# adaLN transformer block with attention and a top-two mixture-of-experts feed-forward

A Trainium2 kernel in raw Bass, and a series of changes to it. Each change is traced through the code, then its result is given.

The kernel normalises and modulates each batch, runs attention with queries and keys split into bf16 parts, adds the gated projection, and then applies a routed feed-forward. `over_batches` runs a software pipeline over the batches: one body scores and exponentiates batch `b`, projects batch `b + 1` and finishes the output of batch `b - 1`, with the small tasks sharing the PSUM bank `misc`. The residual `x1`, the input `h2T` and the routing weights `combT` of every batch are copied by DMA into `x1_all`, `h2T_all` and `combT_all`, and a second loop runs the experts from these, reusing `probs` as scratch. All five engines run their own queues, ordered by counting semaphores whose thresholds, setup aside, grow with the batch index. `combT_ready` starts at one through a bare increment on the scalar engine and then gains one for every evacuation of `combT`.

## The inputs

The reference program's inputs, by name, type and shape:

~~~text
L0_attn_x: float32 [8, 512, 128]
L0_attn_w_qkv: float32 [128, 384]
L0_attn_w_out: float32 [128, 128]
L0_ffn_w_router: float32 [128, 8]
L0_ffn_w_gate: float32 [8, 128, 176]
L0_ffn_w_up: float32 [8, 128, 176]
L0_ffn_w_down: float32 [8, 176, 128]
L0_c: float32 [8, 128]
L0_wmod: float32 [128, 768]
~~~

## The kernel

This version passes the check below. Parts that the changes do not touch are left out, as marked.

~~~python
from contextlib import ExitStack
import concourse.bass as bass
from concourse import mybir
F32 = mybir.dt.float32
BF16 = mybir.dt.bfloat16
ALU = mybir.AluOpType
ACT = mybir.ActivationFunctionType
AX = mybir.AxisListType
def adaln_block(nc, x, w_qkv, w_out, w_router, w_gate, w_up, w_down, c, wmod, out):
    B, N, C = x.shape
    E, _, HID = w_gate.shape
    H = 16
    DH = C // H
    P = 128
    CH = N // P
    G = 4
    NG = H // G
    SLOTS = NG * CH
    AHEAD = SLOTS // 2
    PAIRS = H // 2
    NJ = wmod.shape[1] // C
    SA, CA, GA, SB, CB, GB = range(NJ)
    KT = E * HID // P
    KQ = 6 * DH
    KM = KQ + 3
    VW = 32
    INV_SCALE = float(C) ** -0.5
    LN_EPS, TOPK_EPS, GATE_MIN = 1e-5, 1e-20, 0.25
    Q_PARTS = (0, 0, 0, 1, 1, 2)
    K_PARTS = (0, 1, 2, 0, 1, 0)
    STACKS = 2 * 2 * len(Q_PARTS)
    TASKS = {
# ... lines 33 to 36 left out
    PROJECT = ("xT", "q", "k", "v")
    OUTPUT = ("o0", "o1", "o2", "o3", "attnT", "proj", "x1T", "router", "combT")
    BEFORE = PROJECT + ("max0",)
    def tasks(first, last):
        names = [TASKS[k] for k in sorted(TASKS)]
        names = [n for n in names if not (first and n in OUTPUT)]
        return [n for n in names if not (last and n in PROJECT + ("max0",))]
    SETUP_USES = 4
    def misc_use(b, first, last, name):
        if first is None:
            return SETUP_USES + BEFORE.index(name)
        base = SETUP_USES + len(BEFORE)
        if not first:
            base = base + len(tasks(True, False)) + (b - 1) * len(tasks(False, False))
        return base + tasks(first, last).index(name)
    def tail_use(n):
        return SETUP_USES + len(BEFORE) + len(tasks(True, False)) + (B - 2) * len(tasks(False, False)) \
            + len(tasks(False, True)) + n
    TAIL = OUTPUT
    ctx = ExitStack()
    with ctx:
        def sb(name, shape, dt=F32):
            return ctx.enter_context(nc.sbuf_tensor(name, shape, dt))
        def sem(name):
            return ctx.enter_context(nc.semaphore(name))
        def dram(name, shape, dt):
            return nc.dram_tensor(name, shape, dt, kind="Internal").ap()
# ... lines 64 to 101 left out
        negmax_T = sb("negmax_T", [G * 3 * CH, P], BF16)
        probs = [sb(f"probs{i}", [P, G, N]) for i in range(2)]
        oT = [sb(f"oT{i}", [P, NG, N]) for i in range(2)]
        sums_inv = sb("sums_inv", [P, CH, H])
# ... lines 106 to 128 left out
        r_picked = sb("r_picked", [P, CH, E])
        comb = sb("comb", [P, CH, E])
        comb_rest = sb("comb_rest", [P, CH, E])
        comb_parts = sb("comb_parts", [P, CH, 3, E], BF16)
        combT = sb("combT", [3 * E, N], BF16)
        x1_all = sb("x1_all", [P, B, CH, C])
        h2T_all = sb("h2T_all", [C, B, N])
        combT_all = sb("combT_all", [3 * E, B, N], BF16)
        ga_tmp = probs[0][:].rearrange("p g (j c) -> p (g j) c", c=C).rearrange("p (i b) c -> p i b c", i=2)
        cT_rep = probs[1][:, 0:2, :].rearrange("p g (j c) -> p (g j) c", c=C)
        gate_act = [probs[0][:, i, :] for i in range(2)]
        gated = [probs[i][:, 3, :] for i in range(2)]
        yT = probs[0][:, 2, :]
        hidden = [probs[1][:, i, :] for i in range(2)]
        result = probs[1][:, 2, :]
        def bank(name, n=1):
            return ctx.enter_context(nc.psum_tensor(name, [P, n, N], F32))
        s_row = [bank(f"s_row{i}") for i in range(2)]
        s_col = [bank(f"s_col{i}", 2) for i in range(2)]
        o_acc = bank("o_acc")
        misc = bank("misc")
        misc_f = misc[:, 0, :]
        misc_16 = misc[:, 0, :].bitcast(BF16)
        g_ps = [s_row[0][:, 0, :], s_row[1][:, 0, :]]
        u_ps = [s_col[0][:, 0, :], s_col[0][:, 1, :]]
        c_ps = [s_col[1][:, 0, :], s_col[1][:, 1, :]]
        y_ps = o_acc[:, 0, :]
        t_ps = misc_f
        names = """
            c_loaded wqkv_loaded wo_loaded wr_loaded wmod_loaded wg_loaded wu_loaded wd_loaded
            ident_zeroed ident_ready ident16_ready half_ready sel_ones sel_cut sel_made sel_loaded consts_ready
            c_silu cT_ready rep_ready mod_raw ga_raw mod_step mod_ready
            x_loaded ln1_bn ln1_mv ln1_ve ln1_rstd xn_ready
# ... lines 162 to 166 left out
            r_max_ready r_logit_ready r_exp_ready r_sum_ready r_inv_ready r_score_ready r_sorted_ready
            r_top_ready r_without_ready r_den_ready r_den_inv_ready comb_step comb_split combT_ready combT_kept
            gate_ready up_ready comb_ready gate_acted gated_ready hidden_ready down_done yT_ready
            y_back result_ready result_stored waited
        """.split()
        s = {n: sem(n) for n in names}
        block = ctx.enter_context(nc.Block())
        def over_batches(eng, body):
            body(0, 0, True, False)
            with eng.Fori(0, (B - 2) // 2) as i:
                body(2 * i + 1, 1, False, False)
                body(2 * i + 2, 0, False, False)
            body(B - 1, 1, False, True)
        def group(b, n):
            return NG * b + n
        @block.sync
        def _(sp):
# ... lines 184 to 195 left out
            def load_x(b):
                sp.wait_ge(s["xn_ready"], b)
                sp.sem_inc(s["waited"])
                sp.dma_start(x_in[:], x[bass.ds(b, 1)].rearrange("o (k p) c -> p (o k) c", p=P)).then_inc(s["x_loaded"], 16)
            def stack(b, par):
                sp.wait_ge(s["q_split"], 2 * (b + 1))
                sp.wait_ge(s["k_split"], 2 * (b + 1))
                sp.dma_start(q_scr.rearrange("t r n -> r t n"), q_parts[:]).then_inc(s["parts_stored"], 16)
                sp.dma_start(k_scr.rearrange("t r n -> r t n"), k_parts[:]).then_inc(s["parts_stored"], 16)
                sp.wait_ge(s["parts_stored"], 32 * (b + 1))
                for stack_sb, scr, parts in ((q_stack[par], q_scr, Q_PARTS), (k_stack[par], k_scr, K_PARTS)):
                    for i, part in enumerate(parts):
                        rows = scr[part].rearrange("(r a d) n -> a d r n", a=2, d=DH)
                        for a in range(2):
                            at = 64 * a + DH * i
                            sp.dma_start(stack_sb[at:at + DH, :, :], rows[a]).then_inc(s["stacked"], 16)
                sp.wait_ge(s["stacked"], 16 * STACKS * (b + 1))
            def place_max(b, par, n):
                sp.wait_ge(s["maxT_ready"], group(b, n) + 1)
                sp.dma_start(max_scr, negmax_T[:]).then_inc(s["max_stored"], 16)
                sp.wait_ge(s["max_stored"], 16 * (group(b, n) + 1))
                rows = max_scr.rearrange("(r a s k) q -> a s r (k q)", r=2, a=2, s=3)
                for a in range(2):
                    sp.dma_start(q_stack[par][64 * a + KQ:64 * a + KM, 2 * n:2 * n + 2, :], rows[a]).then_inc(s["max_loaded"], 16)
                sp.wait_ge(s["max_loaded"], 32 * (group(b, n) + 1))
            def load_res(b):
                sp.wait_ge(s["x1_ready"], b)
                sp.sem_inc(s["waited"])
                sp.dma_start(x_res[:], x[bass.ds(b, 1)].rearrange("o (k p) c -> p (o k) c", p=P)).then_inc(s["x_res_loaded"], 16)
            def keep_x1(b):
                sp.wait_ge(s["x1_ready"], b + 1)
                sp.sem_inc(s["waited"])
                sp.dma_start(x1_all[:, bass.ds(b, 1), :, :], x1[:].rearrange("p (o k) c -> p o k c", o=1)).then_inc(s["x1_kept"], 16)
            def keep_h2T(b):
                sp.wait_ge(s["h2T_ready"], b + 1)
                sp.sem_inc(s["waited"])
                sp.dma_start(h2T_all[:, bass.ds(b, 1), :], h2T[:].rearrange("p (o n) -> p o n", o=1)).then_inc(s["h2T_kept"], 16)
            def keep_combT(b):
                sp.wait_ge(s["combT_ready"], b + 2)
                sp.sem_inc(s["waited"])
                sp.dma_start(combT_all[:, bass.ds(b, 1), :], combT[:].rearrange("p (o n) -> p o n", o=1)).then_inc(s["combT_kept"], 16)
            stack(0, 0)
            place_max(0, 0, 0)
            def body(b, par, first, last):
                if not last:
                    load_x(b + 1)
                place_max(b, par, 1)
                if not last:
                    stack(b + 1, 1 - par)
                if not first:
# ... lines 246 to 252 left out
                if not last:
                    place_max(b + 1, 1 - par, 0)
                if not first:
                    keep_combT(b - 1)
            over_batches(sp, body)
            load_res(B - 1)
            keep_x1(B - 1)
            keep_h2T(B - 1)
            keep_combT(B - 1)
            with sp.Fori(0, B) as b:
                sp.wait_ge(s["result_ready"], b + 1)
                sp.sem_inc(s["waited"])
                sp.dma_start(out[bass.ds(b, 1)].rearrange("o (k p) c -> p (o k) c", p=P),
                             result.rearrange("p (k c) -> p k c", c=C)).then_inc(s["result_stored"], 16)
            sp.wait_ge(s["result_stored"], 16 * B)
        @block.gpsimd
        def _(pool):
            nc.gpsimd.memset(ident[:], 0.0).then_inc(s["ident_zeroed"], 1)
            pool.wait_ge(s["ident_zeroed"], 1)
            nc.gpsimd.affine_select(out=ident[:], in_=ident[:], compare_op=ALU.not_equal, fill=1.0, base=0,
                                    pattern=[[-1, P]], channel_multiplier=1).then_inc(s["ident_ready"], 1)
            nc.gpsimd.memset(neg_half[:], -0.5).then_inc(s["half_ready"], 1)
            nc.gpsimd.memset(sel_e[:], 1.0).then_inc(s["sel_ones"], 1)
            pool.wait_ge(s["sel_ones"], 1)
            nc.gpsimd.affine_select(out=sel_e[:], in_=sel_e[:], compare_op=ALU.is_ge, fill=0.0, base=0,
                                    pattern=[[1, E * HID]], channel_multiplier=-HID).then_inc(s["sel_cut"], 1)
            pool.wait_ge(s["sel_cut"], 1)
            nc.gpsimd.affine_select(out=sel_e[:], in_=sel_e[:], compare_op=ALU.is_ge, fill=0.0, base=HID - 1,
                                    pattern=[[-1, E * HID]], channel_multiplier=HID).then_inc(s["sel_made"], 1)
            pool.wait_ge(s["ident_ready"], 1)
            nc.gpsimd.tensor_copy(ident16[:], ident[:]).then_inc(s["ident16_ready"], 1)
            pool.wait_ge(s["half_ready"], 1)
            def rstd(b, mv, ve, out_sb, ln):
                pool.wait_ge(s[f"{ln}_mv"], b + 1)
                pool.sem_inc(s["waited"])
                nc.gpsimd.tensor_scalar(ve[:], mv[:, :, 1], LN_EPS, None, ALU.add).then_inc(s[f"{ln}_ve"], 1)
                pool.wait_ge(s[f"{ln}_ve"], b + 1)
                nc.gpsimd.tensor_tensor(out_sb[:], ve[:], neg_half[:], ALU.pow).then_inc(s[f"{ln}_rstd"], 1)
            def split_rest(b, parts, rest, given, done):
                pool.wait_ge(s[given], b + 1)
                pool.sem_inc(s["waited"])
                nc.gpsimd.tensor_copy(parts[:, 1, :], rest[:]).then_inc(s[done], 1)
                pool.wait_ge(s[done], 2 * b + 1)
                nc.gpsimd.tensor_tensor(parts[:, 2, :], rest[:], parts[:, 1, :], ALU.subtract).then_inc(s[done], 1)
            def split_max(b, n):
                k = group(b, n)
                m = negmax[n % 2]
                pool.wait_ge(s["row_max"], G * CH * (k + 1))
                if not (isinstance(b, int) and b == 0 and n == 0):
                    pool.wait_ge(s["maxT_ready"], k)
                pool.sem_inc(s["waited"])
                nc.gpsimd.tensor_copy(negmax_parts[:, :, 0, :], m[:]).then_inc(s["max_split"], 1)
                pool.wait_ge(s["max_split"], 4 * k + 1)
                nc.gpsimd.tensor_tensor(negmax_rest[:], m[:], negmax_parts[:, :, 0, :], ALU.subtract).then_inc(s["max_split"], 1)
                pool.wait_ge(s["max_split"], 4 * k + 2)
                pool.sem_inc(s["waited"])
                nc.gpsimd.tensor_copy(negmax_parts[:, :, 1, :], negmax_rest[:]).then_inc(s["max_split"], 1)
                pool.wait_ge(s["max_split"], 4 * k + 3)
                nc.gpsimd.tensor_tensor(negmax_parts[:, :, 2, :], negmax_rest[:], negmax_parts[:, :, 1, :], ALU.subtract).then_inc(s["max_split"], 1)
            def fold_ga(b):
                if not (isinstance(b, int) and b == 0):
                    pool.wait_ge(s["x1_ready"], b)
                nc.gpsimd.tensor_tensor(wo_ga[:], wo_sb[:], ga_rows[:, bass.ds(b, 1), :].rearrange("p o c -> p (o c)"), ALU.mult).then_inc(s["wo_ga_ready"], 1)
            def score(b):
                pool.wait_ge(s["r_inv_ready"], b + 1)
                nc.gpsimd.tensor_tensor(r_score[:, :, 0:E], r_exp[:], r_inv[:].unsqueeze(2).to_broadcast([P, CH, E]), ALU.mult).then_inc(s["r_score_ready"], 1)
            def denominator(b):
                pool.wait_ge(s["r_sorted_ready"], b + 1)
                nc.gpsimd.tensor_tensor(r_den[:], r_sorted[:, :, 0], r_sorted[:, :, 1], ALU.add).then_inc(s["r_den_ready"], 1)
                pool.wait_ge(s["r_den_ready"], 2 * b + 1)
                pool.sem_inc(s["waited"])
                nc.gpsimd.tensor_scalar(r_den_eps[:], r_den[:], TOPK_EPS, None, ALU.add).then_inc(s["r_den_ready"], 1)
            def combine(b):
                pool.wait_ge(s["r_without_ready"], b + 1)
                nc.gpsimd.tensor_tensor(r_picked[:], r_score[:, :, 0:E], r_without[:, :, 0:E], ALU.subtract).then_inc(s["comb_step"], 1)
                pool.wait_ge(s["comb_step"], 2 * b + 1)
                pool.wait_ge(s["r_den_inv_ready"], b + 1)
                nc.gpsimd.tensor_tensor(comb[:], r_picked[:], r_den_inv[:].unsqueeze(2).to_broadcast([P, CH, E]), ALU.mult).then_inc(s["comb_step"], 1)
                pool.wait_ge(s["comb_step"], 2 * b + 2)
                if not (isinstance(b, int) and b == 0):
                    pool.wait_ge(s["combT_ready"], b + 1)
                pool.sem_inc(s["waited"])
                nc.gpsimd.tensor_copy(comb_parts[:, :, 0, :], comb[:]).then_inc(s["comb_split"], 1)
                pool.wait_ge(s["comb_split"], 4 * b + 1)
                nc.gpsimd.tensor_tensor(comb_rest[:], comb[:], comb_parts[:, :, 0, :], ALU.subtract).then_inc(s["comb_split"], 1)
                pool.wait_ge(s["comb_split"], 4 * b + 2)
                pool.sem_inc(s["waited"])
                nc.gpsimd.tensor_copy(comb_parts[:, :, 1, :], comb_rest[:]).then_inc(s["comb_split"], 1)
                pool.wait_ge(s["comb_split"], 4 * b + 3)
                nc.gpsimd.tensor_tensor(comb_parts[:, :, 2, :], comb_rest[:], comb_parts[:, :, 1, :], ALU.subtract).then_inc(s["comb_split"], 1)
            def project(b):
                if not (isinstance(b, int) and b == 0):
                    pool.wait_ge(s["parts_stored"], 32 * b)
                split_rest(b, q_parts, q_rest, "q_rest_ready", "q_split")
                split_rest(b, k_parts, k_rest, "k_rest_ready", "k_split")
            rstd(0, mv1, ve1, rstd1, "ln1")
            project(0)
            split_max(0, 0)
# ... lines 351 to 376 left out
        def _(act):
            act.wait_ge(s["c_loaded"], 16)
            nc.scalar.activation(c_act[:], c_sb[:], ACT.Silu).then_inc(s["c_silu"], 1)
            def exp(b, t, pp):
                unit = 2 * (SLOTS * b + t) + pp
                act.wait_ge(s["col_ready"], unit + 1)
                if pp == 0 and not (isinstance(b, int) and b == 0 and t < 2):
                    act.wait_ge(s["pv_done"], SLOTS * b + t - 1)
                nc.scalar.activation(probs[t % 2][:, 2 * pp:2 * pp + 2, :], s_col[pp][:], ACT.Exp,
                                     scale=INV_SCALE).then_inc(s["exp_done"], 1)
            def save_o(b, par, n):
                act.wait_ge(s["pv_done"], SLOTS * b + CH * (n + 1))
                nc.scalar.activation(oT[par][:, n, :], o_acc[:, 0, :], ACT.Copy).then_inc(s["o_saved"], 1)
            def evacuate(use, b, par, name):
                if name == "xT":
                    act.wait_ge(s["misc_full"], use + 1)
                    nc.scalar.activation(hT[:], misc_f, ACT.Identity, scale=mod[:, CA, bass.ds(b, 1)],
                                         bias=mod[:, SA, bass.ds(b, 1)]).then_inc(s["hT_ready"], 1)
                elif name == "q":
                    act.wait_ge(s["misc_full"], use + 1)
                    if not (isinstance(b, int) and b == 0):
                        act.wait_ge(s["parts_stored"], 32 * b)
                    nc.scalar.activation(q_parts[:, 0, :], misc_f, ACT.Copy).then_inc(s["q_high"], 1)
                elif name == "k":
                    act.wait_ge(s["misc_full"], use + 1)
                    if not (isinstance(b, int) and b == 0):
                        act.wait_ge(s["parts_stored"], 32 * b)
                    nc.scalar.activation(k_parts[:, 0, :], misc_f, ACT.Copy).then_inc(s["k_high"], 1)
                elif name == "v":
                    act.wait_ge(s["misc_full"], use + 1)
                    nc.scalar.activation(v_aug[par][:, :, :, 0:DH], misc_f.rearrange("p (k h d) -> p k h d", k=CH, h=H),
                                         ACT.Copy).then_inc(s["v_ready"], 1)
                elif name.startswith("max"):
                    act.wait_ge(s["misc_full"], use + 1)
                    k = group(b, int(name[3:]))
                    if not (isinstance(b, int) and b == 0 and name == "max0"):
                        act.wait_ge(s["max_stored"], 16 * k)
                    nc.scalar.activation(negmax_T[:], misc_16[0:G * 3 * CH, 0:P], ACT.Copy).then_inc(s["maxT_ready"], 1)
                elif name == "attnT":
                    act.wait_ge(s["misc_full"], use + 1)
                    nc.scalar.activation(attnT[:], misc_f, ACT.Copy).then_inc(s["attnT_ready"], 1)
                elif name == "x1T":
                    act.wait_ge(s["misc_full"], use + 1)
                    if not (isinstance(b, int) and b == 0):
                        act.wait_ge(s["h2T_kept"], 16 * b)
                    nc.scalar.activation(h2T[:], misc_f, ACT.Identity, scale=mod[:, CB, bass.ds(b, 1)],
                                         bias=mod[:, SB, bass.ds(b, 1)]).then_inc(s["h2T_ready"], 1)
                elif name == "router":
                    act.wait_ge(s["r_logit_ready"], b + 1)
                    nc.scalar.activation(r_exp[:], r_logit[:], ACT.Exp).then_inc(s["r_exp_ready"], 1)
                elif name == "combT":
                    act.wait_ge(s["misc_full"], use + 1)
                    if not (isinstance(b, int) and b == 0):
                        act.wait_ge(s["combT_kept"], 16 * b)
                    nc.scalar.activation(combT[:], misc_16[0:3 * E, 0:N], ACT.Copy).then_inc(s["combT_ready"], 1)
            act.sem_inc(s["combT_ready"])
            act.wait_ge(s["mod_ready"], 2)
            for name in BEFORE:
                evacuate(misc_use(0, None, None, name), 0, 0, name)
            def body(b, par, first, last):
                for t in range(SLOTS):
                    for half in range(2):
                        exp(b, t, half)
                        if half == 0 and t % CH == 1 and not (first and t == 1):
                            if t == 1:
                                save_o(b - 1, 1 - par, NG - 1)
                            else:
                                save_o(b, par, t // CH - 1)
                        name = TASKS.get((t, half))
                        if name in tasks(first, last):
                            of = b + 1 if name in PROJECT + ("max0",) else b - 1 if name in OUTPUT else b
                            evacuate(misc_use(b, first, last, name), of, 1 - par if of is not b else par, name)
            over_batches(act, body)
            save_o(B - 1, 1, NG - 1)
            for n, name in enumerate(TAIL):
                evacuate(tail_use(n), B - 1, 1, name)
            def scale_y(b):
                act.wait_ge(s["down_done"], KT * (b + 1))
                if not (isinstance(b, int) and b == 0):
                    act.wait_ge(s["y_back"], b)
                nc.scalar.activation(yT, y_ps, ACT.Copy, scale=mod[:, GB, bass.ds(b, 1)]).then_inc(s["yT_ready"], 1)
            def block_body(b, first):
                for k in range(KT):
                    act.wait_ge(s["gate_ready"], KT * b + k + 1)
                    if not (first and k < 2):
                        act.wait_ge(s["gated_ready"], KT * b + k - 1)
                    nc.scalar.activation(gate_act[k % 2], g_ps[k % 2], ACT.Silu).then_inc(s["gate_acted"], 1)
                scale_y(b)
            block_body(0, True)
            with act.Fori(1, B) as b:
                block_body(b, False)
        @block.vector
        def _(dve):
# ... lines 470 to 472 left out
            for i in range(2):
                nc.vector.memset(v_aug[i][:, :, :, DH], 1.0)
                nc.vector.memset(k_stack[i][32:64, :, :], 1.0)
                nc.vector.memset(k_stack[i][96:128, :, :], 1.0)
            nc.vector.memset(r_score[:, :, E:2 * E], -5.0)
            nc.vector.memset(r_top[:], -5.0).then_inc(s["consts_ready"], 1)
            def stats(b, src, bn, mv, ln):
                for k in range(CH):
                    last = nc.vector.bn_stats(bn[:, k, :], src[:, k, :])
                last.then_inc(s[f"{ln}_bn"], 1)
                dve.wait_ge(s[f"{ln}_bn"], b + 1)
                dve.sem_inc(s["waited"])
                for k in range(CH):
                    last = nc.vector.bn_aggr(mv[:, k, :], bn[:, k, :])
                last.then_inc(s[f"{ln}_mv"], 1)
            def normalise(b, src, mv, rstd, out_sb, ln, ready):
                dve.wait_ge(s[f"{ln}_rstd"], b + 1)
                for k in range(CH):
                    last = nc.vector.tensor_scalar(out_sb[:, k, :], src[:, k, :], mv[:, k, 0:1], rstd[:, k:k + 1],
                                                   ALU.subtract, ALU.mult)
                last.then_inc(s[ready], 1)
            def ln1_stats(b):
                dve.wait_ge(s["x_loaded"], 16 * (b + 1))
                stats(b, x_in, bn1, mv1, "ln1")
            def ln1_apply(b):
                normalise(b, x_in, mv1, rstd1, xn, "ln1", "xn_ready")
# ... lines 499 to 506 left out
            def evacuate(use, b, par, name):
                if name == "q":
                    dve.wait_ge(s["q_high"], b + 1)
                    if not (isinstance(b, int) and b == 0):
                        dve.wait_ge(s["q_split"], 2 * b)
                    nc.vector.tensor_tensor(q_rest[:], misc_f, q_parts[:, 0, :], ALU.subtract).then_inc(s["q_rest_ready"], 1)
                elif name == "k":
                    dve.wait_ge(s["k_high"], b + 1)
                    if not (isinstance(b, int) and b == 0):
                        dve.wait_ge(s["k_split"], 2 * b)
                    nc.vector.tensor_tensor(k_rest[:], misc_f, k_parts[:, 0, :], ALU.subtract).then_inc(s["k_rest_ready"], 1)
                elif name in ("o0", "o1", "o2", "o3"):
                    k = int(name[1])
                    dve.wait_ge(s["misc_full"], use + 1)
                    o = misc_f.rearrange("p (h w) -> p h w", w=VW)
                    nc.vector.reciprocal(sums_inv[:, k, :], o[:, :, DH]).then_inc(s["sums_ready"], 1)
                    dve.wait_ge(s["sums_ready"], CH * b + k + 1)
                    nc.vector.tensor_tensor(attn[:, k, :].rearrange("p (h d) -> p h d", h=H), o[:, :, 0:DH],
                                            sums_inv[:, k, :].unsqueeze(2).to_broadcast([P, H, DH]), ALU.mult).then_inc(s["attn_ready"], 1)
                elif name == "proj":
                    dve.wait_ge(s["misc_full"], use + 1)
                    dve.wait_ge(s["x_res_loaded"], 16 * (b + 1))
                    if not (isinstance(b, int) and b == 0):
                        dve.wait_ge(s["x1_kept"], 16 * b)
                    nc.vector.tensor_tensor(x1[:].rearrange("p k c -> p (k c)"), misc_f,
                                            x_res[:].rearrange("p k c -> p (k c)"), ALU.add).then_inc(s["x1_ready"], 1)
                elif name == "router":
                    logits = misc_f[:, 0:CH * E].rearrange("p (k e) -> p k e", e=E)
                    dve.wait_ge(s["misc_full"], use + 1)
                    nc.vector.tensor_reduce(r_max[:], logits, AX.X, ALU.max).then_inc(s["r_max_ready"], 1)
                    dve.wait_ge(s["r_max_ready"], b + 1)
                    nc.vector.tensor_tensor(r_logit[:], logits, r_max[:].unsqueeze(2).to_broadcast([P, CH, E]),
                                            ALU.subtract).then_inc(s["r_logit_ready"], 1)
            def ln2_stats(b):
                dve.wait_ge(s["x1_ready"], b + 1)
                stats(b, x1, bn2, mv2, "ln2")
            def ln2_apply(b):
                normalise(b, x1, mv2, rstd2, x1n, "ln2", "x1n_ready")
            def softmax_sum(b):
                dve.wait_ge(s["r_exp_ready"], b + 1)
                nc.vector.tensor_reduce(r_sum[:], r_exp[:], AX.X, ALU.add).then_inc(s["r_sum_ready"], 1)
                dve.wait_ge(s["r_sum_ready"], b + 1)
                nc.vector.reciprocal(r_inv[:], r_sum[:]).then_inc(s["r_inv_ready"], 1)
            def pick(b):
                dve.wait_ge(s["r_score_ready"], b + 1)
                dve.sem_inc(s["waited"])
                for k in range(CH):
                    last = nc.vector.max(r_sorted[:, k, :], r_score[:, k, 0:E])
                last.then_inc(s["r_sorted_ready"], 1)
                dve.wait_ge(s["r_sorted_ready"], b + 1)
                nc.vector.tensor_copy(r_top[:, :, 0:2], r_sorted[:, :, 0:2]).then_inc(s["r_top_ready"], 1)
                dve.wait_ge(s["r_top_ready"], b + 1)
                dve.sem_inc(s["waited"])
                for k in range(CH):
                    last = nc.vector.match_replace(r_without[:, k, :], r_top[:, k, :], r_score[:, k, :], 0.0)
                last.then_inc(s["r_without_ready"], 1)
            def denominator(b):
                dve.wait_ge(s["r_den_ready"], 2 * (b + 1))
                nc.vector.reciprocal(r_den_inv[:], r_den_eps[:]).then_inc(s["r_den_inv_ready"], 1)
            dve.wait_ge(s["misc_full"], 1)
            nc.vector.tensor_copy(cT[:], misc_f[:, 0:B]).then_inc(s["cT_ready"], 1)
            dve.wait_ge(s["cT_ready"], 1)
            nc.vector.tensor_copy(cT_rep, cT[:].unsqueeze(2).to_broadcast([C, B, P])).then_inc(s["rep_ready"], 1)
            dve.wait_ge(s["misc_full"], 2)
# ... lines 571 to 579 left out
            for i, (g, twice, size) in enumerate((
                    (mod[:, GB, :], mod_tmp[:, 0, :], mod_tmp[:, 1, :]),
                    (ga_rows[:].rearrange(flat), ga_tmp[:, 0].rearrange(flat), ga_tmp[:, 1].rearrange(flat)))):
                nc.vector.tensor_scalar(twice, g, 0.0, 2.0, ALU.is_ge, ALU.mult).then_inc(s["mod_step"], 1)
                dve.wait_ge(s["mod_step"], 3 * i + 1)
                nc.vector.scalar_tensor_tensor(out=size, in0=twice, scalar=-1.0, in1=g, op0=ALU.add, op1=ALU.mult).then_inc(s["mod_step"], 1)
                dve.wait_ge(s["mod_step"], 3 * i + 2)
                nc.vector.tensor_scalar(size, size, GATE_MIN, None, ALU.max).then_inc(s["mod_step"], 1)
                dve.wait_ge(s["mod_step"], 3 * i + 3)
                nc.vector.scalar_tensor_tensor(out=g, in0=twice, scalar=-1.0, in1=size, op0=ALU.add, op1=ALU.mult).then_inc(s["mod_ready"], 1)
            ln1_stats(0)
            ln1_apply(0)
# ... lines 592 to 637 left out
            def store_block(b, first):
                dve.wait_ge(s["y_back"], b + 1)
                if not first:
                    dve.wait_ge(s["result_stored"], 16 * b)
                nc.vector.tensor_tensor(result, t_ps,
                                        x1_all[:, bass.ds(b, 1), :, :].rearrange("p o k c -> p (o k c)"),
                                        ALU.add).then_inc(s["result_ready"], 1)
            def block_body(b, first):
                for k in range(KT):
                    i = KT * b + k
                    dve.wait_ge(s["gate_acted"], i + 1)
                    dve.wait_ge(s["up_ready"], i + 1)
                    nc.vector.tensor_tensor(gated[k % 2], gate_act[k % 2], u_ps[k % 2], ALU.mult).then_inc(s["gated_ready"], 1)
                    dve.wait_ge(s["gated_ready"], i + 1)
                    dve.wait_ge(s["comb_ready"], i + 1)
                    if not (first and k < 2):
                        dve.wait_ge(s["down_done"], i - 1)
                    nc.vector.tensor_tensor(hidden[k % 2], gated[k % 2], c_ps[k % 2], ALU.mult).then_inc(s["hidden_ready"], 1)
                    if k == 2 and not first:
                        store_block(b - 1, False)
            dve.wait_ge(s["x1_kept"], 16 * B)
            block_body(0, True)
            with dve.Fori(1, B) as b:
                block_body(b, False)
            store_block(B - 1, False)
        @block.tensor
        def _(pe):
            pe.wait_ge(s["c_silu"], 1)
            pe.wait_ge(s["ident_ready"], 1)
# ... lines 667 to 680 left out
            def free(b, name):
                if name == "xT":
                    pe.wait_ge(s["hT_ready"], b + 1)
                elif name == "q":
                    pe.wait_ge(s["q_rest_ready"], b + 1)
                elif name == "k":
                    pe.wait_ge(s["k_rest_ready"], b + 1)
                elif name == "v":
                    pe.wait_ge(s["v_ready"], b + 1)
                elif name.startswith("max"):
                    pe.wait_ge(s["maxT_ready"], group(b, int(name[3:])) + 1)
                elif name in ("o0", "o1", "o2", "o3"):
                    pe.wait_ge(s["attn_ready"], CH * b + int(name[1]) + 1)
                elif name == "attnT":
                    pe.wait_ge(s["attnT_ready"], b + 1)
                elif name == "proj":
                    pe.wait_ge(s["x1_ready"], b + 1)
                elif name == "x1T":
                    pe.wait_ge(s["h2T_ready"], b + 1)
                elif name == "router":
                    pe.wait_ge(s["r_logit_ready"], b + 1)
                elif name == "combT":
                    pe.wait_ge(s["combT_ready"], b + 2)
            def task(b, par, name):
                if name == "xT":
                    pe.wait_ge(s["xn_ready"], b + 1)
                    for k in range(CH):
                        last = nc.tensor.transpose(misc_f[:, P * k:P * (k + 1)], xn[:, k, :], ident[:])
                elif name == "q":
                    pe.wait_ge(s["wqkv_loaded"], 16)
                    last = nc.tensor.matmul(misc_f, wqkv_sb[:, 0:C], hT[:], start=True, stop=True)
                elif name == "k":
                    last = nc.tensor.matmul(misc_f, wqkv_sb[:, C:2 * C], hT[:], start=True, stop=True)
                elif name == "v":
                    for k in range(CH):
                        last = nc.tensor.matmul(misc_f[:, C * k:C * (k + 1)], hT[:, P * k:P * (k + 1)], wqkv_sb[:, 2 * C:3 * C],
                                                start=True, stop=True)
                elif name.startswith("max"):
                    pe.wait_ge(s["max_split"], 4 * (group(b, int(name[3:])) + 1))
                    pe.sem_inc(s["waited"])
                    last = nc.tensor.transpose(misc_16[0:G * 3 * CH, 0:P], negmax_parts[:].rearrange("p g s k -> p (g s k)"), ident16[:])
                elif name in ("o0", "o1", "o2", "o3"):
                    k = int(name[1])
                    for n in range(NG):
                        last = nc.tensor.transpose(misc_f[:, P * n:P * (n + 1)], oT[par][:, n, P * k:P * (k + 1)], ident[:])
                elif name == "attnT":
                    for k in range(CH):
                        last = nc.tensor.transpose(misc_f[:, P * k:P * (k + 1)], attn[:, k, :], ident[:])
                elif name == "proj":
                    pe.wait_ge(s["wo_ga_ready"], b + 1)
                    for k in range(CH):
                        last = nc.tensor.matmul(misc_f[:, C * k:C * (k + 1)], attnT[:, P * k:P * (k + 1)], wo_ga[:], start=True, stop=True)
                elif name == "x1T":
                    pe.wait_ge(s["x1n_ready"], b + 1)
                    for k in range(CH):
                        last = nc.tensor.transpose(misc_f[:, P * k:P * (k + 1)], x1n[:, k, :], ident[:])
                elif name == "router":
                    pe.wait_ge(s["wr_loaded"], 16)
                    for k in range(CH):
                        last = nc.tensor.matmul(misc_f[:, E * k:E * (k + 1)], h2T[:, P * k:P * (k + 1)], wr_sb[:], start=True, stop=True)
                elif name == "combT":
                    pe.wait_ge(s["comb_split"], 4 * (b + 1))
                    for k in range(CH):
                        last = nc.tensor.transpose(misc_16[0:3 * E, P * k:P * (k + 1)], comb_parts[:, k, :, :].rearrange("p s e -> p (s e)"), ident16[:])
                last.then_inc(s["misc_full"], 1)
# ... lines 746 to 768 left out
            def weigh(b, par, t):
# ... lines 770 to 773 left out
                for j in range(G):
                    last = nc.tensor.matmul(o_acc[VW * j:VW * (j + 1), 0, :], v_aug[par][:, kc, G * n + j, :],
                                            probs[t % 2][:, j, :], start=(kc == 0), stop=(kc == CH - 1))
                last.then_inc(s["pv_done"], 1)
            pe.wait_ge(s["consts_ready"], 3)
# ... lines 779 to 788 left out
            def owner(b, name):
                return b + 1 if name in PROJECT + ("max0",) else b - 1 if name in OUTPUT else b
            def body(b, par, first, last):
                mine = tasks(first, last)
                before = None
                for t in range(SLOTS):
                    for half in range(2):
# ... lines 796 to 803 left out
                                weigh(b, par, t - 1)
                            elif not first:
                                weigh(b - 1, 1 - par, SLOTS - 1)
                        name = TASKS.get((t, half))
                        if name in mine:
                            if before is not None:
                                free(owner(b, before), before)
                            elif first:
                                free(0, "max0")
                            else:
                                free(b, "max0")
                                pe.wait_ge(s["combT_ready"], b)
                            of = owner(b, name)
                            task(of, par if of is b else 1 - par, name)
                            before = name
            over_batches(pe, body)
            weigh(B - 1, 1, SLOTS - 1)
            pe.wait_ge(s["o_saved"], NG * B)
            before = "combT"
            for i, name in enumerate(TAIL):
                free(B - 2 if i == 0 else B - 1, before)
                task(B - 1, 1, name)
                before = name
# ... lines 827 to 833 left out
            def down(b, k):
                pe.wait_ge(s["hidden_ready"], KT * b + k + 1)
                if k == 0 and not (isinstance(b, int) and b == 0):
                    pe.wait_ge(s["yT_ready"], b)
                nc.tensor.matmul(y_ps, wd_sb[:, k, :], hidden[k % 2], start=(k == 0), stop=(k == KT - 1)).then_inc(s["down_done"], 1)
            def block_body(b, first):
                h = h2T_all[:, bass.ds(b, 1), :].rearrange("p o n -> p (o n)")
                cw = combT_all[:, bass.ds(b, 1), :].rearrange("p o n -> p (o n)")
                for k in range(KT):
                    i = KT * b + k
                    if not (first and k < 2):
                        pe.wait_ge(s["gate_acted"], i - 1)
                    nc.tensor.matmul(g_ps[k % 2], wg_sb[:, P * k:P * (k + 1)], h, start=True, stop=True).then_inc(s["gate_ready"], 1)
                    if not (first and k < 2):
                        pe.wait_ge(s["gated_ready"], i - 1)
                    nc.tensor.matmul(u_ps[k % 2], wu_sb[:, P * k:P * (k + 1)], h, start=True, stop=True).then_inc(s["up_ready"], 1)
                    if not (first and k < 2):
                        pe.wait_ge(s["hidden_ready"], i - 1)
                        pe.sem_inc(s["waited"])
                    nc.tensor.matmul(c_ps[k % 2], sel[:, P * k:P * (k + 1)], cw, start=True, stop=True).then_inc(s["comb_ready"], 1)
                    if k == 1 and not first:
                        back(b - 1)
                    if k > 0:
                        down(b, k - 1)
                down(b, KT - 1)
            def back(b):
                pe.wait_ge(s["yT_ready"], b + 1)
                if not (isinstance(b, int) and b == 0):
                    pe.wait_ge(s["result_ready"], b)
                for k in range(CH):
                    last = nc.tensor.transpose(t_ps[:, P * k:P * (k + 1)], yT[:, P * k:P * (k + 1)], ident[:])
                last.then_inc(s["y_back"], 1)
            block_body(0, True)
# ... lines 867 to 869 left out
_INS = ['L0_attn_x', 'L0_attn_w_qkv', 'L0_attn_w_out', 'L0_ffn_w_router', 'L0_ffn_w_gate', 'L0_ffn_w_up', 'L0_ffn_w_down', 'L0_c', 'L0_wmod']
def kernel(**inputs):
# ... lines 872 to 876 left out
    for name in _INS:
        a = np.ascontiguousarray(inputs[name])
        arrays[f"in_{name}"] = a
        args.append(nc.dram_tensor(f"in_{name}", a.shape, mybir.dt.from_np(a.dtype), kind="ExternalInput").ap())
    out = nc.dram_tensor("out", inputs["L0_attn_x"].shape, F32, kind="ExternalOutput").ap()
# ... lines 882 to 884 left out
~~~

## The check

Each version is built for the chip and then run in the instruction-level simulator with its race detector on. The run must end, and the outputs must be finite and agree with the reference within bounds. A version can fail by a data race (a PSUM bank conflict among them), a semaphore race, a deadlock, NaN or inf, wrong values, a read of memory that it has not written, or a refusal by the build. The simulator fills memory that was never written with NaN and refuses most reads of bytes that still belong to an earlier tile.

## Change 1, to the kernel above

~~~diff
--- before.py
+++ after.py
@@ -137,8 +137,8 @@
         ga_tmp = probs[0][:].rearrange("p g (j c) -> p (g j) c", c=C).rearrange("p (i b) c -> p i b c", i=2)
         cT_rep = probs[1][:, 0:2, :].rearrange("p g (j c) -> p (g j) c", c=C)
         gate_act = [probs[0][:, i, :] for i in range(2)]
-        gated = [probs[i][:, 3, :] for i in range(2)]
-        yT = probs[0][:, 2, :]
+        gated = probs[0][:, 2, :]
+        yT = probs[0][:, 3, :]
         hidden = [probs[1][:, i, :] for i in range(2)]
         result = probs[1][:, 2, :]
         def bank(name, n=1):
@@ -231,7 +231,7 @@
                 sp.sem_inc(s["waited"])
                 sp.dma_start(h2T_all[:, bass.ds(b, 1), :], h2T[:].rearrange("p (o n) -> p o n", o=1)).then_inc(s["h2T_kept"], 16)
             def keep_combT(b):
-                sp.wait_ge(s["combT_ready"], b + 2)
+                sp.wait_ge(s["combT_ready"], b + 1)
                 sp.sem_inc(s["waited"])
                 sp.dma_start(combT_all[:, bass.ds(b, 1), :], combT[:].rearrange("p (o n) -> p o n", o=1)).then_inc(s["combT_kept"], 16)
             stack(0, 0)
@@ -330,7 +330,7 @@
                 nc.gpsimd.tensor_tensor(comb[:], r_picked[:], r_den_inv[:].unsqueeze(2).to_broadcast([P, CH, E]), ALU.mult).then_inc(s["comb_step"], 1)
                 pool.wait_ge(s["comb_step"], 2 * b + 2)
                 if not (isinstance(b, int) and b == 0):
-                    pool.wait_ge(s["combT_ready"], b + 1)
+                    pool.wait_ge(s["combT_ready"], b)
                 pool.sem_inc(s["waited"])
                 nc.gpsimd.tensor_copy(comb_parts[:, :, 0, :], comb[:]).then_inc(s["comb_split"], 1)
                 pool.wait_ge(s["comb_split"], 4 * b + 1)
@@ -647,12 +647,12 @@
                     i = KT * b + k
                     dve.wait_ge(s["gate_acted"], i + 1)
                     dve.wait_ge(s["up_ready"], i + 1)
-                    nc.vector.tensor_tensor(gated[k % 2], gate_act[k % 2], u_ps[k % 2], ALU.mult).then_inc(s["gated_ready"], 1)
+                    nc.vector.tensor_tensor(gated, gate_act[k % 2], u_ps[k % 2], ALU.mult).then_inc(s["gated_ready"], 1)
                     dve.wait_ge(s["gated_ready"], i + 1)
                     dve.wait_ge(s["comb_ready"], i + 1)
                     if not (first and k < 2):
                         dve.wait_ge(s["down_done"], i - 1)
-                    nc.vector.tensor_tensor(hidden[k % 2], gated[k % 2], c_ps[k % 2], ALU.mult).then_inc(s["hidden_ready"], 1)
+                    nc.vector.tensor_tensor(hidden[k % 2], gated, c_ps[k % 2], ALU.mult).then_inc(s["hidden_ready"], 1)
                     if k == 2 and not first:
                         store_block(b - 1, False)
             dve.wait_ge(s["x1_kept"], 16 * B)
@@ -812,7 +812,7 @@
                                 free(0, "max0")
                             else:
                                 free(b, "max0")
-                                pe.wait_ge(s["combT_ready"], b)
+                                pe.wait_ge(s["combT_ready"], b - 1)
                             of = owner(b, name)
                             task(of, par if of is b else 1 - par, name)
                             before = name
~~~

The change uses one `gated` buffer instead of two, swaps in `probs[0][:, 3, :]` for `yT`, and lowers by one the `combT_ready` thresholds in `keep_combT`, `combine` and the tensor engine's `body`. Two things are to be checked: whether `keep_combT(b)` reads `combT` only after batch `b` is written there, and whether `gated` is rewritten only after the previous `hidden` multiply has read it.

`combT` is written only by the scalar engine's evacuation, which adds one to `combT_ready`. Ahead of every evacuation, `act.sem_inc(s["combT_ready"])` has already put the count at 1, so batch `b` brings it to `b + 2`. `keep_combT(b)` now waits for `b + 1`, a value that batch `b - 1` reaches. For batch 0 the threshold is 1, and the bare increment alone meets it. The sync engine reaches `keep_combT(0)` in the body of batch 1, behind `place_max(2, 0, 0)`, which counts `maxT_ready` and no evacuation of `combT`. The tensor engine's `body` waits for `max0` and also for `combT_ready` before its first task, and the second wait would be redundant if `max0` came after `combT`; so `combT` is the later task of a body, and `maxT_ready` does not imply it. The wait holds nothing back, and the DMA reads a `combT` that has no data.

The single `gated` is a second fault. Its write for `k = 1` waits for `gate_acted` and `up_ready` at 2, and neither count depends on the `hidden` multiply of `k = 0` that still reads it.

That loop stands behind `dve.wait_ge(s["x1_kept"], 16 * B)`, which needs `keep_x1(B - 1)`, queued on the sync engine after `keep_combT(0)`. The read of unwritten `combT` is therefore met first.

Verdict: it reads memory that it has not written, or goes out of bounds.

Result: the version read memory that it had not written, or went out of bounds.

~~~text
RuntimeError: Attempt to read data for sbuf tensor combT (id: 78) accessed memory that's uninitialized
~~~

## Change 2, to the kernel above

~~~diff
--- before.py
+++ after.py
@@ -231,7 +231,7 @@
                 sp.sem_inc(s["waited"])
                 sp.dma_start(h2T_all[:, bass.ds(b, 1), :], h2T[:].rearrange("p (o n) -> p o n", o=1)).then_inc(s["h2T_kept"], 16)
             def keep_combT(b):
-                sp.wait_ge(s["combT_ready"], b + 2)
+                sp.wait_ge(s["combT_ready"], b + 1)
                 sp.sem_inc(s["waited"])
                 sp.dma_start(combT_all[:, bass.ds(b, 1), :], combT[:].rearrange("p (o n) -> p o n", o=1)).then_inc(s["combT_kept"], 16)
             stack(0, 0)
@@ -330,7 +330,7 @@
                 nc.gpsimd.tensor_tensor(comb[:], r_picked[:], r_den_inv[:].unsqueeze(2).to_broadcast([P, CH, E]), ALU.mult).then_inc(s["comb_step"], 1)
                 pool.wait_ge(s["comb_step"], 2 * b + 2)
                 if not (isinstance(b, int) and b == 0):
-                    pool.wait_ge(s["combT_ready"], b + 1)
+                    pool.wait_ge(s["combT_ready"], b)
                 pool.sem_inc(s["waited"])
                 nc.gpsimd.tensor_copy(comb_parts[:, :, 0, :], comb[:]).then_inc(s["comb_split"], 1)
                 pool.wait_ge(s["comb_split"], 4 * b + 1)
@@ -429,7 +429,6 @@
                     if not (isinstance(b, int) and b == 0):
                         act.wait_ge(s["combT_kept"], 16 * b)
                     nc.scalar.activation(combT[:], misc_16[0:3 * E, 0:N], ACT.Copy).then_inc(s["combT_ready"], 1)
-            act.sem_inc(s["combT_ready"])
             act.wait_ge(s["mod_ready"], 2)
             for name in BEFORE:
                 evacuate(misc_use(0, None, None, name), 0, 0, name)
@@ -700,7 +699,7 @@
                 elif name == "router":
                     pe.wait_ge(s["r_logit_ready"], b + 1)
                 elif name == "combT":
-                    pe.wait_ge(s["combT_ready"], b + 2)
+                    pe.wait_ge(s["combT_ready"], b + 1)
             def task(b, par, name):
                 if name == "xT":
                     pe.wait_ge(s["xn_ready"], b + 1)
@@ -812,7 +811,7 @@
                                 free(0, "max0")
                             else:
                                 free(b, "max0")
-                                pe.wait_ge(s["combT_ready"], b)
+                                pe.wait_ge(s["combT_ready"], b - 1)
                             of = owner(b, name)
                             task(of, par if of is b else 1 - par, name)
                             before = name
~~~

The change removes the scalar engine's initial increment of `combT_ready` and lowers by one the thresholds in `keep_combT`, `combine`, `free` and the tensor engine's `body`. Two things are to be checked: whether every wait on `combT_ready` still names the same evacuation of `combT` as before, and whether `combine` rewrites `comb_parts` only after the previous batch's transposes have read it.

With `act.sem_inc(s["combT_ready"])` gone, the count starts at 0 and the evacuation of batch `b` brings it to `b + 1`, where it used to bring it to `b + 2`. The thresholds fall by the same one. `keep_combT(b)` and `free(b, "combT")` ask for `b + 1`, which batch `b` reaches. `combine(b)` asks for `b`, which batch `b - 1` reaches. The tensor engine's `body` asks for `b - 1`, which batch `b - 2` reaches. In the body of batch 1 that is 0, and no evacuation is owed there, since `tasks` drops `OUTPUT` from the first body. Each wait names the evacuation it named.

The `combT` task of batch `b - 1` reads `comb_parts` in `CH` transposes, and the last one carries `misc_full`. Matmuls complete in program order, so that increment covers all of them. The scalar engine waits for `misc_full` at `use + 1` before the evacuation that raises `combT_ready` to `b`. `combine(b)` waits for `b` before its first copy into `comb_parts[:, :, 0, :]`, and its later writes follow through `comb_split`. The rewrite comes after the reads.

Verdict: it passes the check.

Result: the version passed the check.

## Change 3, on top of change 2

~~~diff
--- before.py
+++ after.py
@@ -137,8 +137,8 @@
         ga_tmp = probs[0][:].rearrange("p g (j c) -> p (g j) c", c=C).rearrange("p (i b) c -> p i b c", i=2)
         cT_rep = probs[1][:, 0:2, :].rearrange("p g (j c) -> p (g j) c", c=C)
         gate_act = [probs[0][:, i, :] for i in range(2)]
-        gated = [probs[i][:, 3, :] for i in range(2)]
-        yT = probs[0][:, 2, :]
+        gated = probs[0][:, 2, :]
+        yT = probs[0][:, 3, :]
         hidden = [probs[1][:, i, :] for i in range(2)]
         result = probs[1][:, 2, :]
         def bank(name, n=1):
@@ -646,12 +646,12 @@
                     i = KT * b + k
                     dve.wait_ge(s["gate_acted"], i + 1)
                     dve.wait_ge(s["up_ready"], i + 1)
-                    nc.vector.tensor_tensor(gated[k % 2], gate_act[k % 2], u_ps[k % 2], ALU.mult).then_inc(s["gated_ready"], 1)
+                    nc.vector.tensor_tensor(gated, gate_act[k % 2], u_ps[k % 2], ALU.mult).then_inc(s["gated_ready"], 1)
                     dve.wait_ge(s["gated_ready"], i + 1)
                     dve.wait_ge(s["comb_ready"], i + 1)
                     if not (first and k < 2):
                         dve.wait_ge(s["down_done"], i - 1)
-                    nc.vector.tensor_tensor(hidden[k % 2], gated[k % 2], c_ps[k % 2], ALU.mult).then_inc(s["hidden_ready"], 1)
+                    nc.vector.tensor_tensor(hidden[k % 2], gated, c_ps[k % 2], ALU.mult).then_inc(s["hidden_ready"], 1)
                     if k == 2 and not first:
                         store_block(b - 1, False)
             dve.wait_ge(s["x1_kept"], 16 * B)
~~~

The change replaces the two alternating `gated` buffers with one at `probs[0][:, 2, :]` and moves `yT` to `probs[0][:, 3, :]`. Two things are to be checked: whether each write of `gated` comes after the previous `hidden` multiply has finished reading it, and whether `yT` in its new place shares no bytes with a buffer in use between `scale_y` and `back`.

In trip `i` the vector engine writes `gated`, then multiplies it by `c_ps[k % 2]` into `hidden` and signals `hidden_ready`. The next write of the same `gated` waits for `gate_acted` and `up_ready` at `i + 2`. In the first block, trip 1 needs both at 2. The tensor engine's gate and up matmuls for `k = 1` skip their waits under `if not (first and k < 2)`, and the scalar engine skips its wait on `gated_ready` too. No increment on that path depends on the multiply of trip 0, and no printed line of the vector engine waits for `hidden_ready`. With alternating buffers the two operations touched different bytes; now write 1 lands on what multiply 0 reads.

Only queue order stands between them, and the Trainium skill's VectorE page says the drain between two operations is no data-visibility fence. The write of `gated` is thus unsynchronised with the earlier read.

`yT` takes `probs[0][:, 3, :]`. `gate_act` holds slots 0 and 1 of `probs[0]`, `gated` holds slot 2, and `hidden` and `result` lie in `probs[1]`. No bytes are shared there, so the fault is the race on `gated`.

Verdict: it fails with a data race.

Result: the version failed with a data race.

~~~text
RaceCondition: Single-core race (core 0)
WRITE(probs0) without proper synchronization with prior op READ(probs0) which is DVE instruction #931, but this WRITE is only synchronized with DVE instructions through #930.
Prior Instruction I-3405 : DVE TensorTensor wait:S[comb_ready]>=1 out=[dt.float32@probs1_set:[[2048, 128], [1, 512]]] in=[dt.float32@probs0_set+1024:[[2048, 128], [1, 512]], dt.float32@s_col1_set:[[1024, 128], [1, 512]]] op=AluOpType.mult  update:S[hidden_ready]++1
Current Instruction I-3408 : DVE TensorTensor wait:S[up_ready]>=2 out=[dt.float32@probs0_set+1024:[[2048, 128], [1, 512]]] in=[dt.float32@probs0_set+512:[[2048, 128], [1, 512]], dt.float32@s_col0_set+512:[[1024, 128], [1, 512]]] op=AluOpType.mult  update:S[gated_ready]++1
~~~

## Change 4, to the kernel above

~~~diff
--- before.py
+++ after.py
@@ -305,7 +305,7 @@
                 pool.wait_ge(s["max_split"], 4 * k + 1)
                 nc.gpsimd.tensor_tensor(negmax_rest[:], m[:], negmax_parts[:, :, 0, :], ALU.subtract).then_inc(s["max_split"], 1)
                 pool.wait_ge(s["max_split"], 4 * k + 2)
-                pool.sem_inc(s["waited"])
+                pool.wait_ge(s["half_ready"], 1)
                 nc.gpsimd.tensor_copy(negmax_parts[:, :, 1, :], negmax_rest[:]).then_inc(s["max_split"], 1)
                 pool.wait_ge(s["max_split"], 4 * k + 3)
                 nc.gpsimd.tensor_tensor(negmax_parts[:, :, 2, :], negmax_rest[:], negmax_parts[:, :, 1, :], ALU.subtract).then_inc(s["max_split"], 1)
@@ -320,7 +320,7 @@
                 pool.wait_ge(s["r_sorted_ready"], b + 1)
                 nc.gpsimd.tensor_tensor(r_den[:], r_sorted[:, :, 0], r_sorted[:, :, 1], ALU.add).then_inc(s["r_den_ready"], 1)
                 pool.wait_ge(s["r_den_ready"], 2 * b + 1)
-                pool.sem_inc(s["waited"])
+                pool.wait_ge(s["half_ready"], 1)
                 nc.gpsimd.tensor_scalar(r_den_eps[:], r_den[:], TOPK_EPS, None, ALU.add).then_inc(s["r_den_ready"], 1)
             def combine(b):
                 pool.wait_ge(s["r_without_ready"], b + 1)
@@ -330,8 +330,8 @@
                 nc.gpsimd.tensor_tensor(comb[:], r_picked[:], r_den_inv[:].unsqueeze(2).to_broadcast([P, CH, E]), ALU.mult).then_inc(s["comb_step"], 1)
                 pool.wait_ge(s["comb_step"], 2 * b + 2)
                 if not (isinstance(b, int) and b == 0):
-                    pool.wait_ge(s["combT_ready"], b + 1)
-                pool.sem_inc(s["waited"])
+                    pool.wait_ge(s["combT_ready"], b)
+                pool.wait_ge(s["half_ready"], 1)
                 nc.gpsimd.tensor_copy(comb_parts[:, :, 0, :], comb[:]).then_inc(s["comb_split"], 1)
                 pool.wait_ge(s["comb_split"], 4 * b + 1)
                 nc.gpsimd.tensor_tensor(comb_rest[:], comb[:], comb_parts[:, :, 0, :], ALU.subtract).then_inc(s["comb_split"], 1)
~~~

The change replaces three increments of `waited` on the GPSIMD engine with waits on `half_ready`, and lowers by one the `combT_ready` threshold in `combine`. Two things are to be checked: whether `combine` rewrites `comb_parts` only after the previous batch's transposes have read it, and whether a wait on `half_ready` can stand where the increment stood ahead of each `tensor_copy` and `tensor_scalar`.

The scalar engine's bare increment stays, so batch `b` brings `combT_ready` to `b + 2`, and the threshold `b` in `combine(b)` is met by batch `b - 2`. This wait no longer covers the transposes of batch `b - 1`. `combine(b)` opens, however, with `r_without_ready` at `b + 1`. That needs `r_score_ready`, then `r_inv_ready`, `r_sum_ready`, `r_exp_ready` and `r_logit_ready`, each once per batch, and the last needs `misc_full` for the `router` task of batch `b`. The tensor engine runs that task a body later than the `combT` task of batch `b - 1`, or in the tail for the last batch. The Trainium skill's TensorE page has matmuls complete in program order, so the transposes have read `comb_parts` before `combine(b)` begins.

`half_ready` is raised by the memset of `neg_half`, and the queue already passes `pool.wait_ge(s["half_ready"], 1)` before `rstd` is first called. The new waits are met at once and cannot block. The setup holds `tensor_copy(ident16[:], ident[:])` behind a constant wait, and `combine` puts two waits before one multiply. Nothing printed waits for `waited`, and the data waits on `max_split`, `r_den_ready` and `comb_step` remain.

Verdict: it passes the check.

Result: the version passed the check.
